# A change to a kernel

A Trainium2 kernel in raw Bass for eight cores. Each change is traced through the code before it is run; then its result is given, and at the end why.

## The inputs

The reference program's inputs, by name, type and shape, before any split over the cores:

~~~text
L0_attn_hidden_states: float32 [8, 512, 128]
L0_attn_Wq: float32 [128, 128]
L0_attn_Wk: float32 [128, 128]
L0_attn_Wv: float32 [128, 128]
L0_attn_Wb: float32 [128, 4]
L0_attn_conv_w_q: float32 [128, 4]
L0_attn_conv_w_k: float32 [128, 4]
L0_attn_conv_w_v: float32 [128, 4]
L0_attn_fir_short_w: float32 [4, 32, 5]
L0_attn_fir_long_w: float32 [4, 32, 64]
L0_attn_mlp_w1: float32 [144, 128]
L0_attn_mlp_b1: float32 [128]
L0_attn_mlp_w2: float32 [128, 4]
L0_attn_mlp_b2: float32 [4]
L0_attn_logit_temp: float32 [1]
L0_attn_conv_res_logit: float32 [4]
L0_attn_rms_w: float32 [32]
L0_attn_Wo: float32 [128, 128]
L0_ffn_W_r: float32 [128, 128]
L0_ffn_W_k: float32 [128, 128]
L0_ffn_W_v: float32 [128, 128]
L0_ffn_mu_r: float32 [128]
L0_ffn_mu_k: float32 [128]
L1_attn_in_proj_w: float32 [512, 128]
L1_attn_conv1d_w: float32 [256, 1, 4]
L1_attn_conv1d_bias: float32 [256]
L1_attn_x_proj_w: float32 [96, 256]
L1_attn_dt_proj_w: float32 [256, 64]
L1_attn_dt_proj_b: float32 [256]
L1_attn_A_log: float32 [256, 16]
L1_attn_D: float32 [256]
L1_attn_conv1db_w: float32 [256, 1, 4]
L1_attn_conv1db_bias: float32 [256]
L1_attn_x_projb_w: float32 [96, 256]
L1_attn_dt_projb_w: float32 [256, 64]
L1_attn_dt_projb_b: float32 [256]
L1_attn_A_b_log: float32 [256, 16]
L1_attn_D_b: float32 [256]
L1_attn_out_proj_w: float32 [128, 256]
L1_attn_fft_conv_w: float32 [512, 512, 5]
L1_attn_fft_conv_b: float32 [512]
L1_ffn_integration_weight: float32 [128]
L1_ffn_mu: float32 [128]
L1_ffn_router_w1: float32 [128, 32]
L1_ffn_router_b1: float32 [32]
L1_ffn_router_w2: float32 [32, 8]
L1_ffn_router_b2: float32 [8]
L1_ffn_halt_w1: float32 [128, 32]
L1_ffn_halt_b1: float32 [32]
L1_ffn_halt_w2: float32 [32, 1]
L1_ffn_halt_b2: float32 [1]
L1_ffn_expert_w1: float32 [8, 256, 64]
L1_ffn_expert_b1: float32 [8, 64]
L1_ffn_expert_w2: float32 [8, 64, 384]
L1_ffn_expert_b2: float32 [8, 384]
L1_ffn_shared_w1: float32 [256, 64]
L1_ffn_shared_b1: float32 [64]
L1_ffn_shared_w2: float32 [64, 384]
L1_ffn_shared_b2: float32 [384]
L1_ffn_shared_weight: float32 []
L1_ffn_refine_w1: float32 [128, 256]
L1_ffn_refine_b1: float32 [256]
L1_ffn_refine_w2: float32 [256, 128]
L1_ffn_refine_b2: float32 [128]
~~~

## The kernel

This version passes the check below. Parts that the changes do not touch are left out, as marked.

~~~python
import concourse.bass as bass
from concourse import mybir
from contextlib import ExitStack
import numpy as np
F32 = mybir.dt.float32
BF16 = mybir.dt.bfloat16
ALU = mybir.AluOpType
ACT = mybir.ActivationFunctionType
AXX = mybir.AxisListType.X
B, L, D = 8, 512, 128
H, DK, CH = 4, 32, 32
NCH = L // CH
# ... lines 13 to 27 left out
def shape_tables():
# ... lines 29 to 31 left out
    t = {"ident": np.eye(128), "ones_mean": np.full((128, 128), 1 / 128), "head_ones": blk, "head_mean": blk / 32,
# ... lines 33 to 117 left out
class Mem:
# ... lines 119 to 146 left out
        self.ps = [ctx.enter_context(nc.psum_tensor(f"ps{i}", [128, 512], F32)) for i in range(8)]
# ... lines 148 to 150 left out
    def T(self, name):
        a, n = TAT[name]
        return self.t[:, a:a + n]
    def s(self, i):
        return self.work[:, i, :]
# ... lines 156 to 158 left out
class Half:
    def __init__(self, m, h):
        self.m, self.h_no, self.L, self.NT = m, h, L // 2, NT // 2
        self.cols = slice(self.L * h, self.L * h + self.L)
        self.ones, self.small, self.sel, self.W, self.T = m.ones, m.small, m.sel, m.W, m.T
        self.xd, self.hd = m.xd[:, self.cols], m.hd[:, self.cols]
        self.ps = [m.ps[4 * h + i % 4][:, 0:self.L] for i in range(8)]
    def s(self, i):
        return self.m.work[:, i, self.cols]
SM = {"temp": 0, "res": 1, "pconst": 5, "sw": 21, "omsw": 22, "A": 23, "one_mu_r": 87, "one_mu_k": 88}
COMPUTE = ("tensor", "vector", "scalar", "gpsimd")
def emit(eng, parts):
    due = [(next(p, None), i, p) for i, p in enumerate(parts)]
    due = [x for x in due if x[0] is not None]
    while due:
        _, i, p = due.pop(due.index(min(due, key=lambda x: x[:2])))
# ... lines 175 to 177 left out
class Stream:
# ... lines 179 to 181 left out
    def program(self, engine, eng, sems, met):
        for i, (start, (_, progs)) in enumerate(self.stages):
# ... lines 184 to 191 left out
            elif i and engine in progs:
# ... lines 193 to 204 left out
def run_block(nc, *streams):
    streams = [x if isinstance(x, Stream) else Stream((0, x)) for x in streams]
    with ExitStack() as st:
        sems = [stage_sems(nc, st, x, STAGE_SEMS) for x in streams]
        mets = [st.enter_context(nc.semaphore(f"stage_met_{i}")) for i in range(len(streams))]
        with nc.Block() as block:
            for engine, open_ in (("sync", block.sync), ("tensor", block.tensor), ("vector", block.vector),
                                  ("scalar", block.scalar), ("gpsimd", block.gpsimd)):
                if any(engine in progs for x in streams for _, (_, progs) in x.stages):
                    open_(lambda eng, engine=engine: emit(eng, [x.program(engine, eng, sems[i], mets[i]) for i, x in enumerate(streams)]))
# ... lines 215 to 217 left out
def ln_tensor(nc, pe, S, m, x, scr, banks, loaded=0):
# ... lines 219 to 275 left out
def constants(nc, m):
    prep, sm = prep_of(m), m.small
    AT = 45
    def vector(v, S):
# ... lines 280 to 283 left out
        for i, (w, mu, one_mu) in enumerate(((prep[:, 384:512], "mur", "one_mu_r"), (prep[:, 512:640], "muk", "one_mu_k"))):
# ... lines 285 to 297 left out
        link(nc.vector.tensor_copy(sm[:, 5:21], m.T("floor")))
# ... lines 299 to 326 left out
    def tensor(pe, S):
# ... lines 328 to 337 left out
        for b in range(4):
            for r in range(4):
                last = nc.tensor.matmul(m.ps[7][32 * r:32 * r + 32, 256 + 16 * b:272 + 16 * b], m.T("ident")[:, 32 * b:32 * b + 32], rates[:, :, :, r], start=True, stop=True)
        last.then_inc(S["decay_rows"], 1)
    def gpsimd(g, S):
        yield 0
        g.wait_ge(m.loads["tables"], 16)
        nc.gpsimd.tensor_copy(m.eye[:, 0:128], m.T("ident"))
        nc.gpsimd.tensor_copy(m.eye[:, 128:160], m.T("ident_st")).then_inc(m.marks["identities"], 1)
        nc.gpsimd.tensor_copy(m.sel[:, 0:8, :].rearrange("p q (r c) -> p (q r) c", c=32), m.T("ident_st").unsqueeze(2).to_broadcast([128, 32, 32]))
        nc.gpsimd.tensor_copy(m.sel[:, 8:16, :].rearrange("p n (e c) -> p (n e) c", e=2), m.T("ident")[:, 0:16].unsqueeze(2).to_broadcast([128, 16, 64]))
# ... lines 349 to 408 left out
def stream_stat(nc, m, what, s, first=0, end=L, start=False, stop=False):
    bank, row, src = {"mean": (MEAN_PS, 0, streams_of(m)[s]), "sq": (SQ_PS, 32, m.s(STREAM_SQ[s])), "abs": (ABS_PS, 64, m.s(STREAM_ABS[s]))}[what]
    return nc.tensor.matmul(m.ps[bank][row:row + 16, first:end], m.T("stat_sel")[:, 16 * s:16 * s + 16], src[:, first:end], start=start, stop=stop)
# ... lines 412 to 415 left out
def l0_inputs(nc, m, d):
# ... lines 417 to 429 left out
    def tap_weights(g, S):
# ... lines 431 to 433 left out
        for q in range(4):
            nc.gpsimd.tensor_tensor(stacked_taps(m)[:, q, 0:FIR_GROUPS, :], m.T("ident_st").unsqueeze(1).to_broadcast([128, FIR_GROUPS, 32]),
                                    weights[:, q, :].unsqueeze(2).to_broadcast([128, FIR_GROUPS, 32]), ALU.mult).then_inc(m.marks["tap_weights"], 1)
    def tensor(pe, S):
# ... lines 438 to 440 left out
        for i, p in enumerate((2, 0, 1)):
# ... lines 442 to 448 left out
        for i, slot in enumerate((0, 1)):
            pe.wait_ge(S["squares"], i + 1)
            nc.tensor.matmul(m.ps[1 + i][:, :], m.T("head_ones"), m.s(slot), start=True, stop=True).then_inc(S["norms"], 1)
# ... lines 452 to 455 left out
    def scalar(a, S):
        yield 0
        yield from ln_scalar(nc, a, S, m, (0, 1, 2), (0, 1))
        for i, p in enumerate((2, 0, 1)):
# ... lines 460 to 470 left out
        for i, slot in enumerate((RQ, RK)):
            a.wait_ge(S["norms"], i + 1)
            nc.scalar.activation(m.s(slot), m.ps[1 + i][:, :], ACT.Ln, bias=m.small[:, 121:122]).then_inc(S["logs"], 1)
        for i, slot in enumerate((RQ, RK)):
# ... lines 475 to 525 left out
def l0_delta(nc, m):
# ... lines 527 to 534 left out
    FL_STATS_AT = (13, 14)
# ... lines 536 to 540 left out
    gmask = lambda name: m.T(name).unsqueeze(1).to_broadcast([128, GRP, 32])
# ... lines 542 to 547 left out
    low, high = m.T("row_low")[:, 0:1], m.T("row_high")[:, 0:1]
    eye, eye_st = m.eye[:, 0:128], m.eye[:, 128:160].unsqueeze(1).to_broadcast([128, GRP, 32])
    def tensor(pe, S):
# ... lines 551 to 645 left out
        for n in range(1, NCH):
# ... lines 647 to 662 left out
            if n in FL_STATS_AT:
                pe.wait_ge(S["abs_sq"], 6)
                part = FL_STATS_AT.index(n)
                for what in ("mean", "sq", "abs"):
                    stream_stat(nc, m, what, 1, 256 * part, 256 * part + 256)
        hidden(nc, m, 3)
    def vector(v, S):
# ... lines 670 to 680 left out
        for i, s in enumerate(LEVELS):
# ... lines 682 to 792 left out
    def gpsimd(g_, S):
# ... lines 794 to 799 left out
        nc.gpsimd.tensor_tensor(ch(m.s(ATT_ST)), ch(m.s(ATT_ST)), st_over_chunks(m.T("causal_st")), ALU.mult).then_inc(S["attn"], 1)
# ... lines 801 to 811 left out
def l0_gate(nc, m):
# ... lines 813 to 821 left out
    def tensor(pe, S):
# ... lines 823 to 844 left out
        for t in range(NT):
            last = nc.tensor.transpose(m.ps[PROB_PS][0:16, 128 * t:128 * t + 128], pr[:, 16 * t:16 * t + 16], m.T("ident"))
# ... lines 847 to 849 left out
        for k in range(4):
            nc.tensor.matmul(m.ps[PB[k]][:, :], m.T("prob_sel")[0:16, 128 * k:128 * k + 128], m.s(PRT)[0:16, :], start=True, stop=True).then_inc(S["prob_bc"], 1)
        yield 42
        pe.wait_ge(S["o_sq"], 1)
        nc.tensor.matmul(m.ps[NORM_PS][:, :], m.T("head_mean"), m.s(T1), start=True, stop=True).then_inc(S["o_ms"], 1)
# ... lines 855 to 964 left out
SKIP = 29
C_XT, C_XP, C_T = 18, 20, 23
C_ACC = 33
C_CREP, C_H, C_DBU, C_HC = 0, (80, 31, 4, 5), (22, 75, 6, 7), 23
# ... lines 969 to 986 left out
def conv_products(m, o, part):
    yq, col = channel_spectra(m), slice(128 * o, 128 * o + 128)
    near = lambda q, k: m.combos[:, q - 1, k, :] if q else yq[:, k, 2:2 + NC]
    return [(m.fw[:, (2, 1, 0, 3, 4)[q], k, col], near(q, k)) for k in range(4) for q in CONV_Q[part][k // 2]]
# ... lines 991 to 1001 left out
def l1_inputs(nc, m):
# ... lines 1003 to 1007 left out
    def near(r):
        y = yq[:, 2 * r:2 * r + 2, :]
        return [(m.combos[:, q, 2 * r:2 * r + 2, :], y[:, :, 2 + off:2 + off + NC], y[:, :, 2 - off:2 - off + NC], op)
                for q, (off, op) in enumerate([(o, op) for op in (ALU.add, ALU.subtract) for o in (1, 2)])]
# ... lines 1012 to 1053 left out
    def scalar(a, S):
# ... lines 1055 to 1096 left out
        for k in range(2):
            for e, out in enumerate((C_ACC + k, SKIP + k)):
                nc.scalar.activation(m.s(out), m.s(C_X1[2 * e + k]), ACT.Copy, scale=m.W("Dp")[:, 2 * e + k:2 * e + k + 1]).then_inc(S["skip"], 1)
    def vector(v, S):
# ... lines 1101 to 1107 left out
        for i, (e, k) in enumerate(i4):
# ... lines 1109 to 1160 left out
        link(nc.gpsimd.memset(yq[:, :, YW - 2:YW], 0.0))
        g.wait_ge(S["xd"], 1)
        for step in row_parts(nc, m, 0):
            link(step)
        for r in range(2):
            g.wait_ge(S["spectra"], 2 * r + 2)
            y = yq[:, 2 * r:2 * r + 2, :]
            mirror, ends = y[:, :, 2 + NF:6 + NF], y[:, :, 6:2:-1]
            link(nc.gpsimd.tensor_copy(mirror, ends) if r == 0 else nc.gpsimd.tensor_scalar(mirror, ends, -1.0, None, ALU.mult))
            for out, a, b, op in near(r):
                last = nc.gpsimd.tensor_tensor(out, a, b, op)
            last.then_inc(S[f"near{r}"], 1)
    return "proj", {"sync": sync, "tensor": tensor, "vector": vector, "scalar": scalar, "gpsimd": gpsimd}
class Named(dict):
    def __init__(self, base, of):
        self.base, self.of = base, of
    def __missing__(self, name):
        self[name] = self.base[f"{self.of}_{name}"]
        return self[name]
def l1_joined(nc, m):
    (_, first), (_, second) = l1_inputs(nc, m), l1_core(nc, m)
    def program(engine):
        def run(eng, S):
            yield from first[engine](eng, Named(S, "in"))
            for t in second[engine](eng, Named(S, "scan")):
                yield SCAN_AT + t
        return run
    return "projscan", {engine: program(engine) for engine in first}
def l1_core(nc, m):
    pc = m.work[:, C_PC, :].bitcast(BF16).rearrange("p (e n) -> p e n", e=2)
    u = m.work[:, C_U:C_U + 4, :]
    xc = lambda o: m.s(C_XC[o])
    sq = xc
    HALF = L // 2 + 1
    DA_PS, B_PS, C_PS, SUM_PS, OUT_PS, POWER_PS = (0, 1), (2, 3), 4, 5, 6, 7
    TILE_COUNT, GROUP = 64, 4
    GROUPS = TILE_COUNT // GROUP
    PHASES = [(k, e) for k in range(2) for e in range(2)]
    def tile_of(i):
        ph, ng, b = i // 16, i % 16 // 4, i % 4
        k, e = PHASES[ph]
        return k, e, ng, b
    rep_no = lambda i: 4 * (i // 16) + i % 4
    last_tile = lambda q: 16 * (q // 4) + 12 + q % 4
    pair_of = lambda i: REPS[rep_no(i) % len(REPS)]
    loaded = lambda i: (m.moved[f"in{rep_no(i) % len(REPS)}"], 64 * (rep_no(i) // len(REPS) + 1))
    hs = [m.s(i) for i in C_H]
    hc = lambda i: m.s(C_HC + i % 8)
    h_of, dbu_of = (lambda i: hs[i % len(hs)]), (lambda i: m.s(C_DBU[i % 4]))
    da_of = lambda i: m.ps[DA_PS[i % 2]]
    units = ([("conv", o, part) for o in range(4) for part in ("odd", "even")]
             + [("chan", t, 0) for t in range(NT)] + [("time", j, part) for j in range(4) for part in ("odd", "even")])
    CONV, CHAN, TIME = 0, 8, 12
    width = {"conv": NC, "chan": L, "time": HALF}
    bank = lambda i: m.ps[UNIT_PS[i % 2]]
    def products(i):
        kind, a, b = units[i]
        if kind == "conv":
            return conv_products(m, a, b)
        if kind == "chan":
            return [(xc(k)[:, 128 * a:128 * a + 128], m.inv[:, k, :]) for k in range(4)]
        c, r = a // 2, a % 2
        odd = b == "odd"
        col = 128 * c + 256 * (r != odd)
        return [(u[:, t, col:col + 128], m.dft[:, int(odd), t, 0:HALF]) for t in range(NT)]
    cut = lambda unit, size: [(unit, j, min(j + size, len(products(unit)))) for j in range(0, len(products(unit)), size)]
    order = [(unit, end, len(products(unit))) for unit, end in EARLY]
    order += [x for i in range(CONV + len(EARLY), CHAN) for x in cut(i, 5)]
    order += [(CHAN, 0, 2), (CHAN + 1, 0, 2), (CHAN, 2, 3), (CHAN + 1, 2, 3), (CHAN, 3, 4), (CHAN + 1, 3, 4)]
    order += [x for i in range(CHAN + 2, len(units)) for x in cut(i, 2)]
    closes = lambda x: x[2] == len(products(x[0]))
    cost = lambda x: (x[2] - x[1]) * width[units[x[0]][0]]
    SPECTRAL_END = 45
    HALF_SUM = TILE_COUNT // 2 + 6
    sm = m.small
    area = m.s(DWORK + 33)[:, 256:400]
    stat = lambda what, k: area[:, 8 * what + k:8 * what + k + 1]
    c_copied = lambda i: i % GROUP == 2 and i // GROUP + 1 < GROUPS
    def operands(unit, first, end):
        kind = units[unit][0]
# ... lines 1241 to 1246 stand in the diff
        late = lambda kind, p: {"conv": CONV, "time": TIME}[kind] + 2 * p + 1
        scalar = [[("leave", u_) for u_ in range(len(units))], [(w, p) for p in p2 for w in ("tanh", "gate")], [("square", p) for p in p2],
                  [(w, k) for k in range(2) for w in ("log", "mag")], [("rstd", k) for k in range(2)], [("branch", k) for k in range(2)]]
        pool = [[("join", p) for p in range(8)], [("xc", p) for p in p2], [("rates", k) for k in range(2)]]
        vector, tensor = [[("stats", k) for k in range(2)]], [[("power", k) for k in range(2)], [("project", k) for k in range(2)]]
        after = {("leave", u_): [("unit", u_)] for u_ in range(len(units))}
        for p in p2:
            after[("join", p)], after[("join", 4 + p)] = [("leave", late("conv", p))], [("leave", late("time", p))]
            after[("tanh", p)], after[("gate", p)], after[("xc", p)] = [("join", p)], [("tanh", p)], [("gate", p)]
            after[("square", p)] = [("join", 4 + p)]
            if p >= 2:
                after[("leave", CONV + 2 * p)] += [("xc", p - 2)]
                after[("leave", TIME + 2 * p)] += [("join", 4 + p - 2)]
        for k in range(2):
            after[("power", k)] = [("square", 2 * k + 1), ("leave", len(units) - 1)] + [("log", 0)] * k
            for a, b in (("log", "power"), ("mag", "log"), ("stats", "mag"), ("rstd", "stats"), ("rates", "rstd"), ("branch", "rates"), ("project", "branch")):
                after[(a, k)] = [(b, k)]
        after[("project", 0)] += [("leave", len(units) - 1)]
        takes = {"leave": 0.4, "square": 0.62, "tanh": 0.64, "gate": 0.64, "log": 0.64, "mag": 0.64, "rstd": 0.4, "branch": 0.64,
                 "join": 1.6, "xc": 1.25, "power": 0.0, "rates": 0.5, "stats": 0.0, "project": 0.0}
        ended, todo, spent, total, slack = {}, list(order), 0, sum(map(cost, order)), 0.0
        at = {engine: [] for engine in ("pieces", "scalar", "pool", "vector", "tensor")}
        for i in range(TILE_COUNT):
            ready = lambda what: all(ended.get(x, i) + LAGS.get(x[0], 0) < i for x in what)
            pieces = []
            while todo and spent + cost(todo[0]) / 2 <= total * min(1, (i + 1) / SPECTRAL_END) and ready(operands(*todo[0])):
                x = todo.pop(0)
                pieces.append(x)
                spent += cost(x)
                if closes(x):
                    ended[("unit", x[0])] = i
            at["pieces"].append(pieces)
            slack = min(slack + 0.45, 0.9)
            for engine, queues, room in (("scalar", scalar, 1.0 - 0.6 * c_copied(i)), ("pool", pool, 0.01 if slack > -1.0 else 0.0), ("vector", vector, 1.0), ("tensor", tensor, 1.0)):
                now = []
                for queue in queues:
                    while queue and ready(after[queue[0]]):
                        need = takes[queue[0][0]] + 0.22 * (queue[0][0] == "leave" and units[queue[0][1]][0] == "chan")
                        if need > room and engine != "pool" or room <= 0:
                            break
                        room -= need
                        if engine == "pool":
                            slack -= need
                        now.append(queue.pop(0))
                        ended[now[-1]] = i
                at[engine].append(now)
        assert not todo and not any(scalar + pool + vector + tensor), (todo, scalar, pool, vector, tensor)
        return at
    at = plan()
    def sync(sp, S):
        yield 0
        for q in range(4, 4 * len(PHASES)):
            if q == 4:
                for i in range(1, 4):
                    sp.wait_ge(m.moved[f"out{i}"], 16)
                for j in range(4):
                    sp.wait_ge(m.moved[f"in{j}"], 64)
            if q >= len(REPS):
                sp.wait_ge(S["dbu"], last_tile(q - len(REPS)) + 1)
                sp.wait_ge(S["da"], last_tile(q - len(REPS)) + 1)
            load_rows(sp, m, q)
    def tensor(pe, S):
        yield 0
        def b_rows(g):
            _, e, ng, _ = tile_of(GROUP * g)
            if e:
                pe.wait_ge(S["row_parts"], 1)
            if g >= 2:
                pe.wait_ge(S["dbu"], GROUP * (g - 1))
            nc.tensor.matmul(m.ps[B_PS[g % 2]][:, :], m.sel[0:96, ng, :], pc[0:96, e, :], start=True, stop=True).then_inc(S["b_rows"], 1)
        def c_rows(g):
            _, e, ng, _ = tile_of(GROUP * g)
            if g:
                pe.wait_ge(S["c_sb"], g)
            nc.tensor.matmul(m.ps[C_PS][:, :], m.sel[0:96, 4 + ng, :], pc[0:96, e, :], start=True, stop=True).then_inc(S["c_rows"], 1)
        def skip(k):
            pe.wait_ge(S["skip"], k + 1)
            if k:
                pe.wait_ge(S["y"], 1)
            nc.tensor.matmul(m.ps[SUM_PS][:, :], m.T("ident"), m.s(C_ACC + k), start=True, stop=False)
        def project(k, what, first=False, last=False):
            return nc.tensor.matmul(m.ps[OUT_PS][:, :], m.W("outp")[:, 128 * k:128 * k + 128], what, start=first, stop=last)
        def power(k):
            pe.wait_ge(S["unit_out"], len(units))
            pe.wait_ge(S["squares"], 2 * k + 2)
            if k:
                pe.wait_ge(S["mag_log"], 1)
# ... lines 1334 to 1339 stand in the diff
            for i in range(GROUP * g, GROUP * g + GROUP):
                if i < TILE_COUNT - 1:
                    pe.wait_ge(S["hc"], i + 1)
                else:
# ... lines 1344 to 1350 stand in the diff
        pe.wait_ge(made["delta"], 3)
        c_rows(0)
        pe.wait_ge(made["near0"], 1)
        pe.wait_ge(made["spectra"], 4)
        for unit, end in EARLY:
            ps = conv_products(m, 0, ("odd", "even")[unit])
            for j in range(end):
                nc.tensor.matmul(m.ps[UNIT_PS[unit]][:, 0:NC], ps[j][0], ps[j][1], start=(j == 0), stop=False)
        pe.wait_ge(made["delta"], 4)
        for i in range(TILE_COUNT):
            g = i // GROUP
            if i % GROUP == 0 and g + 1 < GROUPS:
                b_rows(g + 1)
                c_rows(g + 1)
            for unit, first, end in at["pieces"][i]:
                kind = units[unit][0]
                if (unit, first) == (EARLY[1][0], EARLY[1][1]) or (unit, first) == (EARLY[0][0], EARLY[0][1]):
                    pe.wait_ge(made["near1"], 1)
                if first == 0 and unit >= 2:
                    pe.wait_ge(S["unit_out"], unit - 1)
                if kind == "chan":
                    pe.wait_ge(S["xc"], end)
                if kind == "time":
                    pe.wait_ge(S["unit_out"], CHAN + end)
                ps = products(unit)
                for j in range(first, end):
                    last = nc.tensor.matmul(bank(unit)[:, 0:width[kind]], ps[j][0], ps[j][1], start=(j == 0), stop=(j == len(ps) - 1))
                if end == len(ps):
                    last.then_inc(S["unit"], 1)
            for what, k in at["tensor"][i]:
                if what == "power":
                    power(k)
                    continue
                if k == 0:
                    pe.wait_ge(S["unit_out"], len(units))
                pe.wait_ge(S["branch"], k + 1)
                project(k, sq(2 * k), first=(k == 0))
                if k:
                    pe.wait_ge(S["y"], 1)
                    project(0, m.s(C_ACC))
            if i % GROUP == 2 and g:
                add(g - 1)
        add(GROUPS - 1)
        pe.wait_ge(S["y"], 2)
        project(1, m.s(C_ACC + 1), last=True).then_inc(S["proj"], 1)
    def scalar(a, S):
        yield 0
        def c_copy(g):
            a.wait_ge(S["c_rows"], g + 1)
            if g >= 2:
                a.wait_ge(S["hc"], GROUP * (g - 1))
            nc.scalar.activation(m.s(C_CREP + g % 2), m.ps[C_PS][:, :], ACT.Copy).then_inc(S["c_sb"], 1)
        def leave(i):
            kind, p, b = units[i]
            w = width[kind]
            a.wait_ge(S["unit"], i + 1)
            bias = {}
            if kind == "chan":
                out = u[:, p, :]
            elif b == "odd":
                out = m.s(C_TH[p % 2])[:, 0:w]
                if kind == "conv" and p >= 2:
                    a.wait_ge(S["xc"], p - 1)
                if kind == "time":
                    a.wait_ge(S["xc"], 4)
                    if p >= 2:
                        a.wait_ge(S["combined"], 4 + p - 1)
            else:
                out = xc(p)[:, 0:w]
                if kind == "conv":
                    bias = {"bias": m.W("fftb")[:, p:p + 1]}
            nc.scalar.activation(out, bank(i)[:, 0:w], ACT.Identity if bias else ACT.Copy, **bias).then_inc(S["unit_out"], 1)
        def tanh(p):
            a.wait_ge(S["combined"], p + 1)
            nc.scalar.activation(m.s(C_TH[p % 2]), xc(p), ACT.Tanh, scale=0.5).then_inc(S["tanh"], 1)
        def gate(p):
            a.wait_ge(S["tanh"], p + 1)
            nc.scalar.activation(m.s(C_TH[p % 2]), m.s(C_TH[p % 2]), ACT.Identity, bias=sm[:, 108:109], scale=0.5).then_inc(S["gated"], 1)
        def square(p):
            a.wait_ge(S["combined"], 4 + p + 1)
# ... lines 1431 to 1444 left out
        def branch(k):
            a.wait_ge(S["rates"], k + 1)
            nc.scalar.activation(sq(2 * k), sq(2 * k), ACT.Identity, bias=stat(6, k), scale=stat(4, k)).then_inc(S["branch"], 1)
        do = {"leave": leave, "tanh": tanh, "gate": gate, "square": square, "log": log, "mag": mag, "rstd": rstd, "branch": branch}
        for i in range(TILE_COUNT):
            k, e, ng, b = tile_of(i)
            if i >= 2:
                a.wait_ge(S["h"], i - 1)
            if ng == 0:
                a.wait_ge(*loaded(i))
            c = 16 * b + 4 * (2 * e + k) + ng
            nc.scalar.activation(da_of(i)[:, :], m.s(pair_of(i)[0]), ACT.Exp, scale=m.a_rep[:, c:c + 1]).then_inc(S["da"], 1)
            if i == 0:
                c_copy(0)
            if c_copied(i):
                c_copy(i // GROUP + 1)
            for what, which in at["scalar"][i]:
                do[what](which)
    def vector(v, S):
        yield 0
        link = linker(v, S["chain"])
        def dbu(i):
            _, _, ng, _ = tile_of(i)
            v.wait_ge(S["b_rows"], i // GROUP + 1)
            if ng == 0:
                v.wait_ge(*loaded(i))
            if i >= len(C_DBU):
                v.wait_ge(S["h"], i - len(C_DBU) + 1)
            nc.vector.tensor_tensor(dbu_of(i), m.s(pair_of(i)[1]), m.ps[B_PS[i // GROUP % 2]][:, :], ALU.mult).then_inc(S["dbu"], 1)
        made = Named(S.base, "in")
        dbu(0)
        for i in range(TILE_COUNT):
            if i == 1:
                v.wait_ge(made["pool_chain"], 8)
                v.wait_ge(made["skip"], 4)
            if i + 1 < TILE_COUNT:
                dbu(i + 1)
            _, e, _, _ = tile_of(i)
            v.wait_ge(S["dbu"], i + 1)
            v.wait_ge(S["da"], i + 1)
            if i >= len(hs):
                v.wait_ge(S["hc"], i - len(hs) + 1)
            s = slice(None) if e == 0 else slice(None, None, -1)
            nc.vector.tensor_tensor_scan(h_of(i)[:, s], da_of(i)[:, s], dbu_of(i)[:, s], 0.0, ALU.mult, ALU.add).then_inc(S["h"], 1)
            if i == HALF_SUM:
                v.wait_ge(S["summed"], TILE_COUNT // 2)
                nc.vector.tensor_tensor(m.s(C_ACC), m.s(C_ZS), m.ps[SUM_PS][:, :], ALU.mult).then_inc(S["y"], 1)
            for _, k in at["vector"][i]:
                v.wait_ge(S["mag"], k + 1)
                nc.vector.bn_stats(area[:, 64 + 8 * k:70 + 8 * k], sq(2 * k)).then_inc(S["bn"], 1)
                v.wait_ge(S["bn"], k + 1)
                nc.vector.bn_aggr(area[:, k:k + 9:8], area[:, 64 + 8 * k:70 + 8 * k]).then_inc(S["stats"], 1)
        last = TILE_COUNT - 1
        v.wait_ge(S["h"], last + 1)
        v.wait_ge(S["c_sb"], GROUPS)
        v.wait_ge(S["summed"], last - 7)
        nc.vector.tensor_tensor(hc(last), h_of(last), m.s(C_CREP + (GROUPS - 1) % 2), ALU.mult).then_inc(S["hc_last"], 1)
        v.wait_ge(S["summed"], TILE_COUNT)
        nc.vector.tensor_tensor(m.s(C_ACC + 1), m.s(C_ZS + 1), m.ps[SUM_PS][:, :], ALU.mult).then_inc(S["y"], 1)
        v.wait_ge(S["proj"], 1)
        nc.vector.tensor_tensor(m.xd[:, :], m.x[:, :], m.ps[OUT_PS][:, :], ALU.add)
    def gpsimd(g, S):
        yield 0
        link = linker(g, S["pool_chain"])
        def combine(j):
            unit = (CONV, TIME)[j // 4] + 2 * (j % 4) + 1
            kind, p, _ = units[unit]
            odd, out = m.s(C_TH[p % 2]), xc(p)
            plus, minus = (ALU.add, ALU.subtract) if kind == "conv" or p % 2 else (ALU.subtract, ALU.add)
            low = 3 if kind == "conv" else 1
            g.wait_ge(S["unit_out"], unit + 1)
            if kind == "conv":
                link(nc.gpsimd.tensor_tensor(out[:, L - 2:L], out[:, NC - 2:NC], odd[:, NC - 2:NC], plus))
            link(nc.gpsimd.tensor_tensor(out[:, HALF:L + 1 - low], out[:, HALF - 2:low - 1:-1], odd[:, HALF - 2:low - 1:-1], minus))
            nc.gpsimd.tensor_tensor(out[:, 0:HALF], out[:, 0:HALF], odd[:, 0:HALF], plus).then_inc(S["combined"], 1)
        def finish(p):
            g.wait_ge(S["gated"], p + 1)
            nc.gpsimd.tensor_tensor(xc(p), xc(p), m.s(C_TH[p % 2]), ALU.mult).then_inc(S["xc"], 1)
        def rates(k):
            g.wait_ge(S["rstd"], k + 1)
# ... lines 1525 to 1534 stand in the diff
                g.wait_ge(S["h"], i + 1)
                g.wait_ge(S["c_sb"], i // GROUP + 1)
# ... lines 1537 to 1542 stand in the diff
                    link(next(parts))
                else:
                    next(parts).then_inc(S["row_parts"], 1)
                    g.wait_ge(S["row_parts"], 1)
            for what, which in at["pool"][i]:
                do[what](which)
    return "scan", {"sync": sync, "tensor": tensor, "vector": vector, "scalar": scalar, "gpsimd": gpsimd}
MASK, RF, HID, HM = DWORK, DWORK + 6, DWORK + 7, DWORK + 12
WGT = DWORK + 4
INT, VEL, HALT = DWORK + 16, DWORK + 17, DWORK + 18
SG, SA, SPT, XM, ACCV, TA = DWORK + 19, DWORK + 22, DWORK + 25, DWORK + 28, DWORK + 29, DWORK + 30
TOK, ONE_HOT = 71, 72
TILES = 4
D_LN = (XM, ACCV, TA)
MASK_BANKS = (4, 5, 6)
def mask(m, i):
    return m.work[:, MASK + i // 2, :].bitcast(BF16)[:, 512 * (i % 2):512 * (i % 2) + 512]
def l1_route(nc, m, halves):
    MEAN_B, VAR_B, M1_B, E1_B, LOGIT_B, HALT_B, ROUTE_B = (5, 0), (6, 1), (7, 2), (3, 4, 0, 1), 6, 3, 7
    tok = m.s(TOK)
    lg, mx, m2, eq = tok[:, 0:32], tok[:, 32:36], tok[:, 36:40], tok[:, 40:72]
    picked, apart, wt = tok[:, 72:76], tok[:, 76:80], tok[:, 80:88].rearrange("p (r t) -> p r t", r=2)
    hot = m.s(ONE_HOT).bitcast(BF16)[:, 0:256].rearrange("p (t k) -> p t k", k=64)
    second = hot.rearrange("p t (g k) -> p t g k", g=2)[:, :, :, 8:16]
    twice = lambda ap: ap.unsqueeze(2).to_broadcast([128, NT, 2, 8])
    rb = m.s(ONE_HOT).bitcast(BF16)[:, 512:1024]
    e8 = lambda ap: ap.rearrange("p (t k) -> p t k", k=8)
    b8 = lambda ap: ap.unsqueeze(2).to_broadcast([128, NT, 8])
    dec = m.T("dec").unsqueeze(1).to_broadcast([128, NT, 8])
    eye = m.eye[:, 0:128]
    mask_bank = lambda i: m.ps[MASK_BANKS[i % len(MASK_BANKS)]]
    marks = m.marks
    def tensor(pe, S):
        yield 0
        for h, v in enumerate(halves):
            nc.tensor.matmul(m.ps[MEAN_B[h]][:, v.cols], m.ones, v.xd, start=True, stop=True).then_inc(S["ln_mean"], 1)
        for h, v in enumerate(halves):
            pe.wait_ge(S["ln_squared"], h + 1)
            nc.tensor.matmul(m.ps[VAR_B[h]][:, v.cols], m.ones, v.s(D_LN[1]), start=True, stop=True).then_inc(S["ln_var"], 1)
        for h, v in enumerate(halves):
            pe.wait_ge(S["h_ready"], h + 1)
            nc.tensor.matmul(m.ps[M1_B[h]][:, v.cols], m.W("m1")[:, 0:128], v.hd, start=True, stop=True).then_inc(S["hid"], 1)
        def expert_hidden(i):
            nc.tensor.matmul(m.ps[E1_B[i]][:, :], m.W("e1")[:, 128 * i:128 * i + 128], m.hd, start=True, stop=True).then_inc(S["hid"], 1)
        expert_hidden(0)
        for h in range(2):
            pe.wait_ge(marks["hidden"], h + 1)
            for t in (2 * h, 2 * h + 1):
                last = nc.tensor.matmul(m.ps[LOGIT_B][:, 8 * t:8 * t + 8], m.s(HID)[:, 128 * t:128 * t + 128], m.W("rw2"), start=True, stop=True)
        last.then_inc(S["logits"], 1)
        for i in range(1, 4):
            expert_hidden(i)
        yield 12
        pe.wait_ge(S["one_hot"], 1)
        pe.wait_ge(marks["hidden"], 6)
        def masks(i):
            if i >= len(MASK_BANKS):
                pe.wait_ge(marks["masks"], i - len(MASK_BANKS) + 1)
            nc.tensor.matmul(mask_bank(i)[:, :], m.sel[0:32, 8 + i, :], rb[0:32, :], start=True, stop=True).then_inc(S["mask"], 1)
        for t in range(NT):
            last = nc.tensor.matmul(m.ps[ROUTE_B][0:64, 128 * t:128 * t + 128], hot[:, t, :], eye, start=True, stop=True)
        last.then_inc(S["routes"], 1)
        def spread_weights(h):
            for r in range(2):
                for t in range(2):
                    c = 256 * r + 128 * t
                    last = nc.tensor.matmul(m.ps[ROUTE_B][:, c:c + 128], wt[:, r, 2 * h + t:2 * h + t + 1].to_broadcast([128, 128]), m.T("ident"), start=True, stop=True)
            last.then_inc(S["w_bc"], 1)
        pe.wait_ge(S["routes_low"], 1)
        for i in range(3):
            masks(i)
        nc.tensor.matmul(m.ps[HALT_B][:, :], m.W("hw2"), m.s(HID), start=True, stop=True).then_inc(S["halt_lin"], 1)
        for i in (3, 4):
            masks(i)
        pe.wait_ge(S["weights"], 1)
        pe.wait_ge(marks["routes"], 1)
        spread_weights(0)
        for i in (5, 6, 7):
            masks(i)
        yield W_AT
        pe.wait_ge(marks["weights"], 1)
        spread_weights(1)
    def scalar(a, S):
        yield 0
        nc.scalar.preload_act_table_set(LN_EXP)
        for h, v in enumerate(halves):
            a.wait_ge(S["ln_centred"], h + 1)
            nc.scalar.activation(v.s(D_LN[1]), v.s(D_LN[0]), ACT.Square).then_inc(S["ln_squared"], 1)
        for h, v in enumerate(halves):
# ... lines 1632 to 1636 left out
        for h, v in enumerate(halves):
# ... lines 1638 to 1652 left out
    def vector(v_, S):
# ... lines 1654 to 1657 left out
        for h, v in enumerate(halves):
            v_.wait_ge(S["ln_mean"], h + 1)
            nc.vector.tensor_tensor(v.s(D_LN[0]), v.xd, m.ps[MEAN_B[h]][:, v.cols], ALU.subtract).then_inc(S["ln_centred"], 1)
        for h, v in enumerate(halves):
# ... lines 1662 to 1666 left out
        for r, top in enumerate((mx, m2)):
# ... lines 1668 to 1685 left out
        for h, v in enumerate(halves):
# ... lines 1687 to 1695 left out
def expert_times():
    part = lambda h, it, kinds: [(h, it, w, s) for w in kinds for s in range(3)]
    order = part(0, 0, "bg") + part(1, 0, "b") + [(0, 1, "hid", 0)] + part(1, 0, "g")
    order += part(0, 1, "b") + [(0, 1, "a", 0), (1, 1, "hid", 0)] + part(0, 1, "ag")[1:]
    order += part(1, 1, "b") + [(0, 2, "hid", 0)] + part(1, 1, "a") + [(0, 2, "out", 0)] + part(1, 1, "g")
# ... lines 1701 to 1707 left out
def l1_steps(nc, m, out_dram):
# ... lines 1709 to 1714 left out
    before = (0, len(OUTS[0]))
# ... lines 1716 to 1721 left out
    def tensor(pe, S):
        for it in range(2):
# ... lines 1724 to 1735 left out
            for i, (what, s) in enumerate(OUTS[it]):
# ... lines 1737 to 1739 left out
                if it == 0 and i < TILES:
                    if h_no:
                        pe.wait_ge(*((marks["masks"], 7), (marks["masks"], 8), (marks["masks"], 6), (marks["weights"], 2))[i])
                    elif i == 3:
# ... lines 1744 to 1781 left out
    def scalar(a, S):
        for it in range(2):
# ... lines 1784 to 1798 left out
            for i, (what, s) in enumerate(OUTS[it]):
# ... lines 1800 to 1889 left out
def fold_weights(nc, m, d):
# ... lines 1891 to 1897 left out
    def row_piece(v, S, j):
        t, i, part = j // 4, j % 4 // 2, j % 2
        low, high, first, second, fold = ((RE_LOW, RE_HIGH, RE_LOW, RE_HIGH, ALU.subtract), (IM_LOW, IM_HIGH, IM_HIGH, IM_LOW, ALU.add))[i]
        row = lambda r: m.fw[:, t, r, :]
        if part == 0:
# ... lines 1903 to 1906 left out
    def tap_piece(v, S, j):
        i, k, part = j // 8, j % 8 // 2, j % 2
        lo, hi = [m.fw[:, t, k, :] for t in TAP_PAIRS[i]]
        if part == 0:
# ... lines 1911 to 1936 left out
    def sync(sp, S):
        yield AT + 9
        sp.wait_ge(S["sums"], 10)
        for i, r in enumerate((RE_HIGH, IM_HIGH)):
# ... lines 1941 to 1954 left out
def lay_out(inputs, np):
# ... lines 1956 to 1962 left out
    cols = lambda a: np.reshape(a, (-1, 128)).T
# ... lines 1964 to 1977 left out
    w["Wvf"], w["mur"], w["muk"] = F("W_v").T, F("mu_r"), F("mu_k")
    w["inp"] = C("in_proj_w").T
# ... lines 1980 to 1984 left out
    for e in range(2):
        for k in range(2):
            t[:, e, k, 0:32] = xp[e, 64:96, 128 * k:128 * k + 128].T
            t[:, e, k, 64:128] = xp[e, 0:64, 128 * k:128 * k + 128].T
            u[64:128, e, k] = dp[e, 128 * k:128 * k + 128].T
# ... lines 1990 to 1993 left out
    w["outp"] = C("out_proj_w").T.reshape(2, 128, 128).transpose(1, 0, 2)
# ... lines 1995 to 2008 left out
    w["e1b"] = E("expert_b1").reshape(4, 128).T
# ... lines 2010 to 2021 left out
    arrays["prep"] = np.concatenate([A("Wq"), A("Wk"), A("Wv"), F("W_r").T, F("W_k").T], 1)
    arrays["taps"] = np.concatenate([rows(A("conv_w_" + n).T) for n in "qkv"], 1)
    fw = C("fft_conv_w").transpose(2, 1, 0)
    re, im = fw[:, :256], fw[:, 256:]
    high = lambda part: np.concatenate([z(TAPS, 1, 512), part[:, :128:-1]], 1)
# ... lines 2027 to 2048 left out
~~~

## The check

Each version is built for the chip and then run in the instruction-level simulator with its race detector on. The run must end, and the outputs must be finite and agree with the reference within bounds. A version can fail by a data race, a semaphore race, a deadlock, NaN or inf, wrong values, a read of memory that it has not written, or a refusal by the build. The simulator fills memory that was never written with NaN and refuses most reads of bytes that still belong to an earlier tile. The race detector takes semaphore waits and drains, with what follows from them, as order. Queue order serves between TensorE's matmuls and transposes, except in the row-tile case below; on another engine it does not order a compute instruction's write after an earlier compute instruction's read, whatever the distance. It also counts as data races, when nothing orders them, two engines on one PSUM bank and 32-partition quadrant, reads included; two matmuls from different row tiles of one tiling mode into one bank and quadrant; and two Pool instructions in which different Q7 cores both read or both write the same 16 partitions, the cores being counted from each operand's start partition. A wait on an engine's compute instruction covers its earlier compute instructions. Most reads of SBUF or PSUM bytes last written under another tensor's name are refused, padding included.

## Change 1, to the kernel above

~~~diff
--- before.py
+++ after.py
@@ -1241,6 +1241,7 @@
         free = [("leave", unit - 2)] if first == 0 and unit >= 2 else []
         return free + {"conv": [], "chan": [("xc", end - 1)], "time": [("leave", CHAN + end - 1)]}[kind]
     ROW_PARTS_AT = (0, 1, 2, 3, 4, 5)
+    SKIPS_AT = (2, 4)
     LAGS = {"join": 2, "xc": 2, "rates": 2, "leave": 0, "unit": 0, "stats": 1}
     def plan():
         p2 = range(4)
@@ -1334,6 +1335,7 @@
             for j in range(2):
                 last = nc.tensor.matmul(m.ps[POWER_PS][:, :], m.T("ident"), sq(2 * k + j), start=(j == 0), stop=(j == 1))
             last.then_inc(S["power"], 1)
+        made = Named(S.base, "in")
         def add(g):
             if g in (0, GROUPS // 2):
                 skip(int(g > 0))
@@ -1344,7 +1346,6 @@
                     pe.wait_ge(S["hc_last"], 1)
                 q = slice(32 * (i % 4), 32 * (i % 4) + 32)
                 nc.tensor.matmul(m.ps[SUM_PS][q, :], m.T("ident_st"), hc(i), start=False, stop=(i % 32 >= 28)).then_inc(S["summed"], 1)
-        made = Named(S.base, "in")
         pe.wait_ge(made["pool_chain"], 8)
         pe.wait_ge(made["delta"], 1)
         b_rows(0)
@@ -1525,10 +1526,8 @@
             nc.gpsimd.tensor_tensor(stat(4, k), stat(3, k), sm[:, 114 + k:115 + k], ALU.mult)
             link(nc.gpsimd.tensor_tensor(stat(5, k), stat(3, k), sm[:, 118 + k:119 + k], ALU.mult))
             nc.gpsimd.tensor_tensor(stat(6, k), stat(5, k), stat(0, k), ALU.mult).then_inc(S["rates"], 1)
-        for k in range(2):
-            g.wait_ge(Named(S.base, "in")["skip"], 2 * k + 2)
-            nc.gpsimd.tensor_tensor(m.s(C_ACC + k), m.s(C_ACC + k), m.s(SKIP + k), ALU.add).then_inc(S["skip"], 1)
         parts = row_parts(nc, m, 1)
+        made = Named(S.base, "in")
         do = {"join": combine, "xc": finish, "rates": rates}
         for i in range(TILE_COUNT):
             if i < TILE_COUNT - 1:
@@ -1537,6 +1536,11 @@
                 if i >= 8:
                     g.wait_ge(S["summed"], i - 7)
                 nc.gpsimd.tensor_tensor(hc(i), h_of(i), m.s(C_CREP + i // GROUP % 2), ALU.mult).then_inc(S["hc"], 1)
+            if i in SKIPS_AT:
+                k = SKIPS_AT.index(i)
+                g.wait_ge(made["skip"], 2 * k + 2)
+                nc.gpsimd.tensor_tensor(m.s(C_ACC + k), m.s(C_ACC + k), m.s(SKIP + k), ALU.add).then_inc(S["skip"], 1)
+                g.wait_ge(S["skip"], k + 1)
             if i in ROW_PARTS_AT:
                 g.wait_ge(S["hc"], i + 1)
                 if i < ROW_PARTS_AT[-1]:
~~~

### Trace

1. The diff, in order.
 - `SKIPS_AT = (2, 4)` is a new Python constant.
 - In `tensor`, `made = Named(S.base, "in")` moves above `add`; no instruction moves with it.
 - In `gpsimd`, the two-trip loop before the tiles goes. It held waits on in-stage `skip` at 2 and 4 and two adds `C_ACC+k += SKIP+k`, incrementing scan `skip`. `made` is defined there.
 - In the tile loop the same adds are issued at i=2 (k=0) and i=4 (k=1), after `hc(i)`. Each is preceded by `made["skip"]` at 2k+2 and followed by `g.wait_ge(S["skip"], k + 1)`.

2. Names: `S` in `l1_core` is a `Named` object, so `S.base` exists, and the gpsimd program uses `made` only after its definition. `made["skip"]` resolves to `in_skip`, `S["skip"]` to `scan_skip`; they are different semaphores. The tensor move leaves the later `pe.wait_ge(made["pool_chain"], 8)` with the same object.

3. Are both operands written? ScalarE issues, for k=0, writes to slots 33 and 29, each incrementing in-stage `skip`, then for k=1 slots 34 and 30. Value 2 covers the first pair, 4 the second. The new waits are 2 at i=2 and 4 at i=4, so each add reads finished data. The operands are SBUF at the same start partition, with no PSUM, which Pool may handle.

4. Do the `hc` buffers overwrite `SKIP` before it is read? `hc(i)` is slot 23 + i%8: i=0 gives 23, i=2 gives 25, i=4 gives 27, i=5 gives 28, i=6 gives 29, i=7 gives 30. Slot 29 is read at i=2 and slot 30 at i=4, while their first overwrites come at i=6 and i=7. By the check's rule, queue order on Pool does not order a compute instruction's write after an earlier compute instruction's read, so queue order alone would not do. `g.wait_ge(S["skip"], k + 1)` follows each read and orders it before the overwrite.

5. What else did the removed wait for in-stage `skip` 4 protect? `hc(0)` now writes slot 23 without it, and `row_parts` begins at i=0. ScalarE's skip activations read `C_X1` slots, whose numbers are left out. Could `hc(0)` or a row part overtake them? `hc(0)` waits for `c_sb` 1, incremented by ScalarE's `c_copy(0)`. `l1_joined` runs all of `first["scalar"]` before `second["scalar"]`, so `c_copy(0)` stands behind all four skip activations. A wait on an engine's compute instruction covers its earlier compute instructions, so `hc(0)` is still ordered after them. The row part at i=0 follows a wait for `hc` 1 and inherits this.

6. VectorE: h(0) goes to slot 80, dbu(0) and dbu(1) to 22 and 75. Before dbu(2) and h(1) there is VectorE's own `made["skip"]` 4, unchanged. It never waited on scan `skip`. h(4) waits `hc` 1 and writes slot 80 again, which the adds do not touch; h(5), h(6) and h(7) use 31, 4 and 5.

7. Reader of `C_ACC`: PE at i=6 calls `add(0)`, whose `skip(0)` waits for `scan_skip` 1. That comes from Pool's i=2 add, which depends on in-stage `skip`, h(2) and c_sb 1. Before this point PE needs only `c_sb`, `dbu` and in-stage marks, so there is no cycle. PE's b_rows(2) and c_rows(2) at i=4 need dbu 4 and c_sb 2, neither from the adds. `skip(1)` comes in `add(8)` at i=38, long after Pool's i=4. The counts are 1 and 2, from a single incrementer.

8. Later writers of 33 and 34: VectorE writes `C_ACC` after `summed` 32, behind PE's `skip(0)` read, which itself followed the add. `C_ACC+1` is written after `summed` 64, likewise behind `skip(1)`. Both hold.

9. Neighbours on Pool: at i=2 the order is hc(2), the add with its wait, a wait for `hc` 3, then row part 2. Both tensor ops start at partition 0 over 128 partitions, so each core keeps its own 16 and the cores do not cross. Row parts, whose body is left out, are followed by `link`, and the add is complete before the next part. `combine` can come only after the add's wait. At i=4 the pattern repeats before row part 4, and the last part at i=5 waits on `row_parts`.

10. ScalarE's `leave` at early tiles writes `xc` and `C_TH`; its printed waits never named the adds, and the delay does not drop one. Reloads of REPS slots from `last_tile(0)` = 12 need `da` 13, hence h(11) and hc 8, after both adds.

11. The riskiest access is the late read of slots 29 and 30 against hc(6) and hc(7). The wait on scan `skip` closes it, and `c_sb` stands in for the removed ScalarE wait. The values do not change. The forecast is a pass, with some doubt from unprinted slot numbers.

Verdict before the run: it passes the check (chance of passing: 93 in 100).

### Result

The version passed the check.

## Why change 1 passed

A near version deadlocked:

~~~text
DeadlockException: Deadlock detected!
simulate(): machine quiescent with 40 timeline(s) still parked — deadlock:
  core 0 I-1209: parked on SemWait { wait: SyncWait { sync_type: semaphore, id: 171, ant_name: Some("pool0_27"), wait_mode: sem_ge_imm, wait_value: Some(7), wait_reg: None }, receive_overhead_ns: 29 }
  core 0 I-141: parked on SemWait { wait: SyncWait { sync_type: semaphore, id: 144, ant_name: Some("pool0_0"), wait_mode: sem_ge_imm, wait_value: Some(13), wait_reg: None }, receive_overhead_ns: 0 }
[cut]
~~~

From that version to this one:

~~~diff
--- before.py
+++ after.py
@@ -1242,4 +1242,5 @@
         return free + {"conv": [], "chan": [("xc", end - 1)], "time": [("leave", CHAN + end - 1)]}[kind]
     ROW_PARTS_AT = (0, 1, 2, 3, 4, 5)
+    SKIPS_AT = (2, 4)
     LAGS = {"join": 2, "xc": 2, "rates": 2, "leave": 0, "unit": 0, "stats": 1}
     def plan():
@@ -1321,10 +1322,8 @@
             nc.tensor.matmul(m.ps[C_PS][:, :], m.sel[0:96, 4 + ng, :], pc[0:96, e, :], start=True, stop=True).then_inc(S["c_rows"], 1)
         def skip(k):
-            pe.wait_ge(made["skip"], 4)
+            pe.wait_ge(S["skip"], k + 1)
             if k:
                 pe.wait_ge(S["y"], 1)
-            for j, part in enumerate((C_ACC + k, SKIP + k)):
-                last = nc.tensor.matmul(m.ps[SUM_PS][:, :], m.T("ident"), m.s(part), start=(j == 0), stop=False)
-            last.then_inc(S["skip"], 1)
+            nc.tensor.matmul(m.ps[SUM_PS][:, :], m.T("ident"), m.s(C_ACC + k), start=True, stop=False)
         def project(k, what, first=False, last=False):
             return nc.tensor.matmul(m.ps[OUT_PS][:, :], m.W("outp")[:, 128 * k:128 * k + 128], what, start=first, stop=last)
@@ -1529,4 +1528,5 @@
             nc.gpsimd.tensor_tensor(stat(6, k), stat(5, k), stat(0, k), ALU.mult).then_inc(S["rates"], 1)
         parts = row_parts(nc, m, 1)
+        made = Named(S.base, "in")
         do = {"join": combine, "xc": finish, "rates": rates}
         for i in range(TILE_COUNT):
@@ -1536,7 +1536,10 @@
                 if i >= 8:
                     g.wait_ge(S["summed"], i - 7)
-                elif C_HC + i in (SKIP, SKIP + 1):
-                    g.wait_ge(S["skip"], 2)
                 nc.gpsimd.tensor_tensor(hc(i), h_of(i), m.s(C_CREP + i // GROUP % 2), ALU.mult).then_inc(S["hc"], 1)
+            if i in SKIPS_AT:
+                k = SKIPS_AT.index(i)
+                g.wait_ge(made["skip"], 2 * k + 2)
+                nc.gpsimd.tensor_tensor(m.s(C_ACC + k), m.s(C_ACC + k), m.s(SKIP + k), ALU.add).then_inc(S["skip"], 1)
+                g.wait_ge(S["skip"], k + 1)
             if i in ROW_PARTS_AT:
                 g.wait_ge(S["hc"], i + 1)
~~~

The easiest break is reuse of the `SKIP` slots. `hc = lambda i: m.s(C_HC + i % 8)` puts hc(6) in slot 29 and hc(7) in slot 30, which are `SKIP` and `SKIP + 1`. Here Pool itself reads slot 29 at i=2 and slot 30 at i=4, and `g.wait_ge(S["skip"], k + 1)` orders each read before those writes.

The near version made PE the reader and guarded hc(6) with `g.wait_ge(S["skip"], 2)`. Its second `skip` increment came from `skip(1)`, called by `add(8)` at i=38. That needs the sum over tiles 0 to 31, while Pool is stopped before hc(6): a cycle fixed by the code. `hc` stays at 6. The parked value 7 is likely a wait for hc(6), as in PE's `add(1)` or before h(10). The value 13 is likely sync's `dbu` wait from `last_tile(0) + 1`, since dbu(12) is queued behind h(10). The message names no semaphore by its kernel name.

In this version both increments come from Pool by i=4, and PE's `pe.wait_ge(S["skip"], k + 1)` only consumes them, so the cycle is gone. The pass covers the simulator; a chip run is not run.

The trace in hindsight. The forecast was right. Step 4 decided it, with step 7 for the absence of a cycle. Step 10 is false in "h(11)": `da` 13 needs `h` count 11, so h(10), which waits for `hc` 10 - 4 + 1 = 7. Its "hc 8" is true by another path: `c_copy(3)` stands before da(12) on ScalarE and waits for `hc` 8. hc(6) and hc(7) follow both adds, so the conclusion stands. Step 7's "PE needs only `c_sb`, `dbu` and in-stage marks" is not established: the pieces loop also has `pe.wait_ge(S["unit_out"], unit - 1)`, and whether it fires before i=6 rests on the left-out `EARLY` and `NC`. The pass settles that no deadlock arises there. Steps 5, 9 and 10 leaned on left-out slot numbers and the body of `row_parts`; the clean run settles those for the detector.

To carry over. When a producer waits for a consumer's read before it reuses a buffer, check that the awaited count is reachable from what was produced so far. Here, count 2 came from a step that needed 32 tiles, asked for at tile 6.
